# A change to a kernel

A Trainium2 kernel in raw Bass. Each change is traced through the code before it is run; then its result is given, and at the end why.

## The inputs

From the reference program:

~~~python
kernel_name = 'mk_flamingo_gated_d1_seqx_r4_f0c29f'
~~~

The reference program's inputs, by name, type and shape:

~~~text
x: float32 [64, 128, 512]
ctx_2048: float32 [64, 128, 512]
g_xattn: float32 [1]
g_ffn: float32 [1]
L0_xattn_Wh: float32 [4, 128, 128]
L0_xattn_wg_w: float32 [512, 512]
L0_xattn_wo_w: float32 [512, 512]
L0_xattn_gn_gamma: float32 [512]
L0_xattn_gn_beta: float32 [512]
L0_ffn_gate_w: float32 [1408, 512]
L0_ffn_up_w: float32 [1408, 512]
L0_ffn_down_w: float32 [512, 1408]
L0_ffn_gate_s: float32 [1408]
L0_ffn_up_s: float32 [1408]
L0_ffn_down_s: float32 [512]
~~~

## The kernel

This version passes the check below. Parts that the changes do not touch are left out, as marked.

~~~python
import numpy as np
import concourse.bass as bass
from concourse import mybir
from contextlib import ExitStack
B, S, D, H, HD, NI = 64, 128, 512, 4, 128, 11
INTER = NI * 128
NG = B // 4
LATE = B - 6
NS = 6
NP = (NG - NS) // 2
UP = 256.0
SEMAPHORES = (
# ... lines 13 to 15 left out
    + ["wys", "wyl", "x2s", "x2l"]
    + ["sres", "wld0", "wld1"]
    + ["ones", "eps", "rs", "rs2", "cthi", "ctlo", "sadd", "p15"]
    + ["wq0", "wq1", "wq2", "sst", "gst"]
    + ["p1", "p2", "p3", "p4", "p5", "p6", "p7", "p1c", "p5c", "sa", "sb", "oph", "hsh"]
    + ["sand", "opt", "opl", "oplp", "hsl", "u2", "c12", "c21", "c22", "ha", "hb"]
    + ["G", "tbx", "tbw", "tb2", "z", "v", "w", "lows", "o", "wo", "gm", "um", "dn"]
    + ["tbxh", "tbwh", "tb2h", "scaledhi", "whhi", "cthf", "zhi", "vev", "wev", "vhi", "wohi", "tg", "si", "hhi"]
    + ["st", "mv", "xn", "tbxe", "tbwe", "tb2e", "scaledlo", "whlo", "ctlf", "zlo", "acc", "and", "xlo", "lowm"]
    + ["ad", "ahi", "alo", "flag", "vlo", "wolo", "nm", "nr", "aff", "wm", "wylo", "wyb", "x2b", "x1", "st2", "mv2", "nm2", "xn2", "ds", "h", "hlo"]
    + ["mass", "bound", "lim"]
    + ["oe", "of", "gs", "top", "topd", "all", "inv", "dpk", "dmv"])
class Program:
    def __init__(self, engine, s):
        self.engine, self.s, self.seen = engine, s, {}
    def wait_ge(self, name, value):
        if self.seen.get(name, 0) < value:
            self.seen[name] = value
            self.engine.wait_ge(self.s[name], value)
RSTDS = 4 + B // 2 - 2
def xm(u, i):
    return 4 * u - 4 + i + 1
def xsplit(u, i):
# ... lines 39 to 47 stand in the diff
        return SECOND.get(event, -1)
    if q == 3:
        return 3 + HALVES[event] + (3 if HALVES[event] >= 6 else 0)
    return 5 * (q - 4) + 11 + HALVES[event]
def pairs_at(event, half):
    return [q for q in range(2, B // 2) if half_of(q, event) == half]
def residues(of, j=0):
    return {"gate": 8, "down": 14, "sums": 15 + j}[of]
PARTS = [(0, 0, 5), (1, 0, 5), (0, 5, 9), (1, 5, 9), (0, 9, NI), (1, 9, NI)] + [(i, *part) for i in range(2, 8) for part in ((0, 5), (5, NI))]
def parts_with(m, i, unit):
    n = [k for k, (tile, first, end) in enumerate(PARTS) if tile == i and first <= unit < end][0]
    return len(PARTS) * m + n + 1
def slot_free(p, n):
    g, j = divmod(n, 15)
    if j < 11:
        p.wait_ge("h", 11 * g + j + 1)
    else:
        p.wait_ge("oe", 4 * g + j - 11 + 1)
def gated_layer(nc, x, x_t, ctx_t, wh, wh_t, wg, wo, gate_t, up_t, down_t, cols, rows, decay, eye, out):
    f32, f32r, u32, i32 = mybir.dt.float32, mybir.dt.float32r, mybir.dt.uint32, mybir.dt.int32
    f16, bf16, u16 = mybir.dt.float16, mybir.dt.bfloat16, mybir.dt.uint16
    ALU = mybir.AluOpType
    ACT = mybir.ActivationFunctionType
    AX = mybir.AxisListType
    stack = ExitStack()
    with stack:
# ... lines 74 to 96 left out
        for i in range(2):
            placed(f"wyt{i}", [128, 4, 256])
        wyt = [over(f"wy_part{i}", f"wyt{i}", 0, [128, 4, 256], f16) for i in range(2)]
# ... lines 100 to 127 left out
        xr = placed("xr", [128, 8, 512])
# ... lines 129 to 195 left out
        wo_v = wo.rearrange("(k p) n -> p k n", p=128)
        chunks = [(src[128 * k:128 * k + 128, :], dst[:, k, :])
                  for first in range(2) for src, dst in ((gate_t, gate), (up_t, up)) for k in (first, first + 2)]
# ... lines 199 to 237 left out
        def wyt_of(t):
            if t in (1, 3):
                return wyt_first
            return [w[:, :, 128 * (t % 2):128 * (t % 2) + 128] for w in wyt]
        def wt_of(q):
            return xbuf[:, :, :].rearrange("p t (k n) -> p (t k) n", n=256) if q == 1 else raw[:, 2:4, :].rearrange("p t (k n) -> p (t k) n", n=256)
# ... lines 244 to 247 left out
        def turned_y(q):
            return turned[0] if q % 2 == 0 else turned_odd[0]
# ... lines 250 to 256 left out
        def _(e):
# ... lines 258 to 280 left out
                e.dma_start(dst, src).then_inc(s[f"wld{c % 2}"], 16)
            def w_store(t):
                p.wait_ge("wev", t + 1)
                e.dma_start(w_s[t // 4, :, t % 4, :], tmp[:, t % 2, :]).then_inc(s[f"wst{t % 2}"], 16)
            def low_load(c, half):
                n = 2 * c + half
                p.wait_ge("and", n)
                at = 1408 * (c - 8) + 704 * half
                e.dma_start(stg[:, :], down_flat[:, at:at + 704]).then_inc(s["lowld"], 16)
            def v_load(q):
                if q:
                    p.wait_ge("vlo", q)
                else:
                    p.wait_ge("ctlo", ctl(NG - 1, 1))
                p.wait_ge("vst0", 16 * (q + 1))
                p.wait_ge("vst1", 16 * (q + 1))
                e.dma_start(raw[:, 0:2, :], v_s[:, 2 * q:2 * q + 2, :]).then_inc(s["vld"], 16)
            def w_load(q):
                if q == 0:
                    p.wait_ge("ctlo", ctl(NG - 1, 3))
                elif q == 1:
                    p.wait_ge("sst", 64)
                    p.wait_ge("sand", 16)
# ... lines 304 to 310 stand in the diff
            def down_load(i):
                if i == 0:
                    p.wait_ge("w", B)
                    p.wait_ge("v", B)
                    p.wait_ge("ad", 1)
                rows = slice(384 * i, min(384 * i + 384, INTER))
                e.dma_start(down[:, 3 * i:min(3 * i + 3, NI), :], down_t[rows, :].rearrange("(i p) n -> p i n", p=128)).then_inc(s["dld"], 16)
            def x_again(q):
                if q >= 2:
                    p.wait_ge(f"x1s{q % 2}", 16 * (q // 2))
                else:
                    p.wait_ge("mv", 2 * q + 62)
                    if q:
                        p.wait_ge("ad", 1)
                e.dma_start(xr[:, 2 * (q % 2):2 * (q % 2) + 2, :], x_v[:, 2 * q:2 * q + 2, :]).then_inc(s[f"xa{q % 2}"], 16)
            def x1_store(q):
                p.wait_ge("x1", 2 * q + 2)
                e.dma_start(x1_s[:, 2 * q:2 * q + 2, :], xr[:, 2 * (q % 2):2 * (q % 2) + 2, :]).then_inc(s[f"x1s{q % 2}"], 16)
            def residual(q):
                p.wait_ge(f"x1s{q % 2}", 16 * (q // 2 + 1))
                if q >= 2:
                    p.wait_ge(f"out{q % 2}", 16 * (q // 2))
                else:
                    p.wait_ge("alo", 1)
                e.dma_start(xr[:, 4 + 2 * (q % 2):6 + 2 * (q % 2), :], x1_s[:, 2 * q:2 * q + 2, :]).then_inc(s[f"res{q % 2}"], 16)
            def out_store(q):
                p.wait_ge("of", 2 * q + 2)
                e.dma_start(out_v[:, 2 * q:2 * q + 2, :], xr[:, 4 + 2 * (q % 2):6 + 2 * (q % 2), :]).then_inc(s[f"out{q % 2}"], 16)
            def y_out(q):
                p.wait_ge("wyb", 2 * q - 2)
                if q > 3:
                    p.wait_ge("wyl", 64 * (q - 3))
                e.dma_start(wy_s[q % 2].rearrange("t p n -> p t n"), tbuf).then_inc(s["wys"], 16)
            def x2_out(q):
                p.wait_ge("x2b", 2 * q - 2)
                e.dma_start(x2_s[q].rearrange("t p n -> p t n"), xbuf[:, :, :]).then_inc(s["x2s"], 16)
# ... lines 347 to 352 left out
            def weights_copy(o, k):
                src, first = {G1: (gate, 0), G2: (gate, 2), U2: (up, 2)}[o]
                p.wait_ge("sres", residues("gate"))
                e.dma_start(ws_s[:, :, k, o, :].rearrange("j p n -> p j n"),
                            src[:, first + k, :].rearrange("p (j n) -> p j n", n=128)).then_inc(s["gst"], 16)
            def weights_in(n):
# ... lines 359 to 362 left out
                    p.wait_ge("o", B // 2)
                if n == 1:
                    p.wait_ge("wylo", B // 2 - 2)
                    p.wait_ge("vlo", B // 2)
                if n == 2:
                    p.wait_ge("x1s0", 16 * (B // 4))
                    p.wait_ge("x1s1", 16 * (B // 4))
                if n >= 3:
                    p.wait_ge("p4", n - 2)
                    p.wait_ge("sres", residues("sums", n - 3))
                e.dma_start(wbuf[n % 3][:, :, :, :], ws_s[n % NI]).then_inc(s[f"wq{n % 3}"], 16)
            def pair_in(q):
                p.wait_ge("x2s", 16 * (q - 1))
                if q < 2 * NS + 4:
                    p.wait_ge("wo", B)
                else:
                    p.wait_ge("opl", 5 * ((q - 2 * NS) // 4))
                to = fb if q % 4 < 2 else fa
                blocks_in(x2_s[q], to[:, q % 2, :, :], "x2l")
            def blocks_in(scratch, dst, name):
                src = scratch.rearrange("t (u r) (c a j) -> a r c (t u) j", u=4, c=4, a=4)
                for a in range(4):
                    to = dst[32 * a:32 * a + 32, :, :].rearrange("r c (x j) -> r c x j", j=32)
# ... lines 386 to 392 stand in the diff
                if q > 3:
                    p.wait_ge("tb2e", q + 1)
                blocks_in(x2_s[q], turned_x2(q), "x2l")
            e.dma_start(xr[:, 0, :], x_v[:, 0, :]).then_inc(s["xt0"], 16)
            e.dma_start(xr[:, 1, :], x_v[:, 1, :]).then_inc(s["xl0"], 16)
            e.dma_start(ident[:, :], eye).then_inc(s["xt2"], 16)
            e.dma_start(xr[:, 2, :], x_v[:, 2, :]).then_inc(s["xt1"], 16)
            e.dma_start(xr[:, 3, :], x_v[:, 3, :]).then_inc(s["xl1"], 16)
            e.dma_start(wh_first[0], wh_t.rearrange("h e d -> e h d")).then_inc(s["whr"], 16)
            for k in range(4):
                e.dma_start(tmp[:, k, :], wg[128 * k:128 * k + 128, :]).then_inc(s[f"wgr{k}"], 16)
            ct_load(0, 1)
            e.dma_start(wh_first[1], wh.rearrange("h d e -> d h e")).then_inc(s["whr2"], 16)
            ct_load(0, 0)
            x_load(2)
            xt_load(2)
            x_load(3)
            xt_load(3)
            ct_load(1, 0)
            ct_load(1, 1)
            p.wait_ge("wev", 2)
            x_load(4)
            xt_load(4)
# ... lines 416 to 423 left out
            for g in range(1, NG):
# ... lines 425 to 435 left out
                if not more:
                    p.wait_ge("xlo", xsplit(B // 2 - 1, 1))
                    w_load(0)
                    v_load(1)
                    w_load(1)
                    x_again(0)
# ... lines 442 to 453 left out
                else:
                    v_load(0)
# ... lines 456 to 466 left out
            x_again(1)
            v_load(2)
            w_store(LATE + 1)
            w_store(LATE + 2)
            v_load(3)
            w_store(LATE + 3)
            w_store(LATE + 4)
            w_store(LATE + 5)
            v_load(4)
            for i in range(4):
                down_load(i)
            for g in range(NS):
                for step in range(15):
                    n = 15 * g + step
                    if step == 0 and g:
                        out_store(2 * g - 1)
                    if step == 4:
                        residual(2 * g)
                        residual(2 * g + 1)
                    if n >= 14 and n <= 74 and (n - 14) % 12 == 0:
                        c = (n - 14) // 12
                        weights_copy((G1, G2, U2)[c // 2], c % 2)
                    for half in (2 * n, 2 * n + 1):
                        for q in pairs_at("x2_out", half):
                            x2_out(q)
                        for q in pairs_at("x1_out", half):
                            x1_store(q)
                        for q in pairs_at("y_out", half):
                            y_out(q)
# ... lines 496 to 513 stand in the diff
                            for q in range(4):
                                pair_in(2 * NS + q)
                        if step in (8, 9, 10):
                            weights_in(step - 8)
                    if step == 13:
                        out_store(2 * g)
            out_store(2 * NS - 1)
            for m in range(NP):
                q = 2 * NS + 4 * m
                for j in range(NI):
                    n = NI * m + j
                    if j == 2 and m:
                        out_store(q - 1)
                    if j == 6:
                        residual(q)
                        residual(q + 1)
                    if n and j and n + 2 < NI * NP:
                        weights_in(n + 2)
                    if j == NI - 1 and m + 1 < NP:
                        weights_in(n + 3)
                    if j in (2, 4, 6, 8) and m + 1 < NP:
                        pair_in(q + 3 + j // 2)
                out_store(q)
# ... lines 537 to 548 left out
        def _(e):
            p = Program(e, s)
            def xt_hi(t):
                p.wait_ge("tbx", t + 1)
                e.copy(xt_to(t, 0), bank_x(t)).then_inc(s["tbxh"])
            def x_hi(u, half):
# ... lines 555 to 557 left out
                e.copy(unit_to(u, 0, half), unit(u, half)).then_inc(s["tbxh"])
            def ct_hi(g, h):
# ... lines 560 to 562 left out
                e.copy(ct[g % 2][0][:, h, :], raw[:, h, :]).then_inc(s["cthf"])
            def z_hi(n):
                p.wait_ge("z", n + 1)
                e.copy(zt[:, 0, n % 4, :], pz[n % 2]).then_inc(s["zhi"])
            def ct_first(h):
                p.wait_ge(f"ct{h // 2}", 16)
                e.copy(ct[0][0][:, h, :], raw[:, h, :]).then_inc(s["cthf"])
# ... lines 570 to 579 left out
            def v_out(t):
# ... lines 581 to 585 left out
                e.copy(tmp[:, 2 + t % 2, :].rearrange("p (h n) -> p h n", h=4), ps[t % 2][:, :, 0, :]).then_inc(s["vev"])
# ... lines 587 to 599 left out
            def v_hi(q):
# ... lines 601 to 607 left out
                e.copy(vs_of(q)[0], raw[:, 0:2, :]).then_inc(s["vhi"])
# ... lines 609 to 624 left out
            def affine(dst, src):
# ... lines 626 to 628 left out
            def y_affine(t):
                p.wait_ge("inv", 5)
                p.wait_ge("tbw", t + 1)
                if t >= 2:
                    p.wait_ge("wm", t - 1)
                affine(tile_of(turned[0], t), bank_y(t))
            def y_pair_affine(q):
                p.wait_ge("wyl", 64 * (q - 1))
                affine(turned_y(q), turned_y(q))
            def wy_hi(t):
                p.wait_ge("wm", t + 1)
                if t == 1:
                    p.wait_ge("v", B)
                elif t:
                    p.wait_ge("wo", t - 1)
                e.copy(wyt_of(t)[0][:, :, :], tile_of(wt_of(t // 2), t)).then_inc(s["tbwh"])
            def norm2_pair(q):
                for t in (2 * q, 2 * q + 1):
                    p.wait_ge("nm2", q - 1)
                    if t >= 6:
                        p.wait_ge("x2b", t - 5)
                    else:
                        p.wait_ge("tb2", t - 1)
                    e.activation(xn[:, t % 2, :], xr[:, t % 4, :], ACT.Identity, bias=nm2[:, t % 8:t % 8 + 1],
                                 scale=rs2[:, t % 8:t % 8 + 1]).then_inc(s["xn2"])
            def x2_hi(t):
                p.wait_ge("tb2", t + 1)
                e.copy(x2_to(t, 0), bank_y(t)).then_inc(s["tb2h"])
# ... lines 657 to 663 stand in the diff
                e.copy(x2_pair(q, 0), turned_x2(q)[:, :, :]).then_inc(s["tb2h"])
            def hidden_hi(m):
                p.wait_ge("h", m + 1)
                if m == 0:
                    p.wait_ge("w", B)
                e.copy(hid[0][m % 11], tmp[:, m % 3, :]).then_inc(s["hhi"])
            def operand_hi(m, k):
                o = (A1, B2, A2, T1, T2, T3, T4)[k]
                if k == 0 and m == 0:
                    p.wait_ge("um", NI * NS)
                elif k == 0:
                    p.wait_ge("p4", NI * m)
                if k == 0:
                    p.wait_ge("x2l", 64 * (2 * NS + 4 * m + 2))
                if k >= 3:
                    p.wait_ge("opt", 4 * m + {T1: 1, T3: 2, T2: 3, T4: 4}[o])
                e.copy(split(o, 0), before_split(o)).then_inc(s["oph"])
            def p1_copy(n):
                p.wait_ge("p1", n + 1)
                if n >= 2:
                    p.wait_ge("c21", n - 1)
                e.copy(p1b[n % 2][:, :], bank_p1[n % 2]).then_inc(s["p1c"])
            def p5_copy(n):
# ... lines 687 to 689 left out
                e.copy(p5b[n % 2][:, :], bank_p5[n % 2]).then_inc(s["p5c"])
# ... lines 691 to 702 left out
            def split_hi(m, part):
# ... lines 704 to 708 left out
                else:
                    p.wait_ge("wo", B)
                    p.wait_ge("wylo", B // 2 - 2)
                    p.wait_ge("tb2e", 2 + 2 * NS)
                    p.wait_ge("x2s", 16 * (B // 2 - 2))
                e.copy(hsp[t % 2][0][:, i0:i1, :], hall[:, i0:i1, 128 * i:128 * i + 128]).then_inc(s["hsh"])
            def down_pack(i):
                if i == 0:
                    p.wait_ge("dld", 64)
                    p.wait_ge("o", 4)
                    p.wait_ge("wo", 4)
                e.copy(down_first[:, 3 * i:min(3 * i + 3, NI), :], down[:, 3 * i:min(3 * i + 3, NI), :].bitcast(bf16)[:, :, 1::2]).then_inc(s["dpk"])
# ... lines 721 to 751 left out
            e.copy(whs[:, 0, :, :], wh_first[1]).then_inc(s["whhi"])
# ... lines 753 to 776 left out
            for g in range(1, NG):
# ... lines 778 to 790 left out
                else:
                    v_hi(0)
# ... lines 793 to 836 left out
            v_hi(1)
# ... lines 838 to 843 left out
            v_hi(2)
# ... lines 845 to 850 left out
            v_hi(3)
# ... lines 852 to 857 left out
            def attention(half):
                for q in pairs_at("hi", half):
                    wy_pair_hi(q)
                for q in pairs_at("v_hi", half):
                    if q + 1 < B // 2:
                        v_hi(q + 1)
                for q in pairs_at("normal", half):
                    y_normal(2 * q)
                    y_normal(2 * q + 1)
                for q in pairs_at("affine", half):
                    y_pair_affine(q)
                for q in pairs_at("norm2", half):
# ... lines 870 to 908 left out
        def _(e):
            p = Program(e, s)
            def stats(t):
# ... lines 912 to 920 left out
            def norm(t):
# ... lines 922 to 925 left out
                e.tensor_scalar(xn[:, t % 2, :], xr[:, t % 4, :], mv[:, t % 8, 0:1], rs[:, t % 8:t % 8 + 1],
                                ALU.subtract, ALU.mult).then_inc(s["xn"])
            def xt_lo(t):
                p.wait_ge("tbxh", t + 1)
                e.tensor_tensor(xt_to(t, 1), bank_x(t), xt_to(t, 0), ALU.subtract).then_inc(s["tbxe"])
            def normal(u, steps=(0, 1)):
                p.wait_ge("tbx", u + 3)
                p.wait_ge(f"xt{(u - 2) % 3}", 16 * ((u - 2) // 3 + 2))
                for i in steps:
                    op, value = ((ALU.subtract, ptb[:, 0:2, :]), (ALU.mult, ptb[:, 2:4, :]))[i]
# ... lines 936 to 940 left out
            def z_lo(n):
                p.wait_ge("zhi", n + 1)
                e.tensor_tensor(zt[:, 1, n % 4, :], pz[n % 2], f(zt[:, 0, n % 4, :]), ALU.subtract).then_inc(s["zlo"])
# ... lines 944 to 959 left out
            def wg_lo(k):
                p.wait_ge("scaledhi", k + 2)
                e.scalar_tensor_tensor(wgs[1][:, k, :], tmp[:, k, :], lim[:, 5:6], wgs[0][:, k, :], ALU.mult, ALU.subtract).then_inc(s["scaledlo"])
# ... lines 963 to 969 left out
            def scale_tops():
                p.wait_ge("cols", 16)
                scales = colsb[:, 0:2 * NI].rearrange("p (c i) -> p c i", c=2)
                affine = colsb[:, 2 * NI + 2:2 * NI + 10].rearrange("p (c k) -> p c k", c=2)
                e.scalar_tensor_tensor(mags[:, :, :], scales, -1.0, scales, ALU.mult, ALU.max).then_inc(s["all"])
# ... lines 975 to 977 left out
                e.scalar_tensor_tensor(gb[:, :, :], affine, -1.0, affine, ALU.mult, ALU.max).then_inc(s["all"])
# ... lines 979 to 981 left out
                e.scalar_tensor_tensor(gb[:, 0, :], gb[:, 0, :], D ** 0.5, gb[:, 1, :], ALU.mult, ALU.add).then_inc(s["all"])
                p.wait_ge("all", 22)
                e.tensor_tensor(gb[:, 0, :], gb[:, 0, :], wo_lim[:, 0, :], ALU.mult).then_inc(s["all"])
# ... lines 985 to 989 left out
            def scale_powers():
# ... lines 991 to 993 left out
                e.scalar_tensor_tensor(inv[:, 0:2], inv[:, 4:6], 4.0, inv[:, 6:8], ALU.mult, ALU.mult).then_inc(s["all"])
                e.tensor_scalar(inv[:, 10:11], inv[:, 8:9], inv[:, 9:10], lim[:, 4:5], ALU.mult, ALU.mult).then_inc(s["all"])
                p.wait_ge("all", 27)
                e.tensor_tensor(inv[:, 2:3], inv[:, 0:1], inv[:, 1:2], ALU.mult).then_inc(s["all"])
# ... lines 998 to 1001 left out
                e.tensor_scalar(inv[:, 11:12], inv[:, 10:11], D * 2.0 ** -14, None, ALU.mult).then_inc(s["all"])
# ... lines 1003 to 1007 left out
                affine = colsb[:, 2 * NI + 2:2 * NI + 10].rearrange("p (c k) -> p c k", c=2)
                factors = wo_lim[:, 0:1, :].broadcast_to((128, 2, 4))
                e.scalar_tensor_tensor(gb[:, :, :], affine, inv[:, 13:14], factors, ALU.mult, ALU.mult).then_inc(s["inv"])
# ... lines 1011 to 1029 left out
            def v_lo(q):
                p.wait_ge("vhi", q + 1)
                e.tensor_tensor(vs_of(q)[1], raw[:, 0:2, :], f(vs_of(q)[0]), ALU.subtract).then_inc(s["vlo"])
# ... lines 1033 to 1038 left out
            def wo_lo(k):
                p.wait_ge("wohi", 2 * k + 2)
                e.scalar_tensor_tensor(wos[1][k], wo_from(k), wo_lim[:, 1, k:k + 1], wos[0][k], ALU.mult, ALU.subtract).then_inc(s["wolo"])
            def wg_top(k):
                e.tensor_reduce(wg_max[:, k:k + 1], wgs[0][:, k, :], AX.X, ALU.max, apply_absolute_value=True).then_inc(s["lim"])
            def y_stats(t):
                p.wait_ge("o", t // 2 + 1)
                e.bn_stats(st[:, t % 4, :], po[:, :, t % 2, :]).then_inc(s["st"])
                p.wait_ge("st", B + t + 1)
                e.bn_aggr(mv[:, t % 8, :], st[:, t % 4, :]).then_inc(s["mv"])
            def y_normal(t):
                p.wait_ge("rs", RSTDS + t + 1)
                p.wait_ge("mv", B + t + 1)
                if t >= 2:
                    p.wait_ge("tbw", t - 1)
                e.tensor_scalar(nbuf[:, t % 2, :].rearrange("p (a n) -> p a n", a=2), po[:, :, t % 2, :],
                                mv[:, t % 8, 0:1], rs[:, t % 8:t % 8 + 1], ALU.subtract, ALU.mult).then_inc(s["nr"])
            yb_read = [("vst1", 16 * (B // 2))]
            def y_blocks(t):
                p.wait_ge("nr", t + 1)
                if t >= 6:
                    p.wait_ge("wys", 16 * (t // 2 - 2))
                else:
                    p.wait_ge("alo", 1)
                e.transpose(tbuf[:, t % 2, :], nbuf[:, t % 2, :]).then_inc(s["wyb"])
            def wy_mul(t):
                p.wait_ge("aff", t + 1)
                p.wait_ge(f"wl{t // 2 % 2}", 16)
                wt = tile_of(wt_of(t // 2), t)
                e.tensor_tensor(wt, wt, tile_of(turned[0], t), ALU.mult).then_inc(s["wm"])
# ... lines 1069 to 1075 stand in the diff
                                ALU.subtract).then_inc(s["tbwe"])
            def x1(t):
                p.wait_ge("wo", t + 1)
                p.wait_ge(f"xa{t // 2 % 2}", 16 * (t // 4 + 1))
                p.wait_ge("inv", 6)
                e.scalar_tensor_tensor(xr[:, t % 4, :], py(t), tgx[:, 0:1], xr[:, t % 4, :], ALU.mult, ALU.add).then_inc(s["x1"])
            def stats2(t):
                p.wait_ge("x1", t + 1)
                e.bn_stats(st2[:, t % 4, :], xr[:, t % 4, :]).then_inc(s["st2"])
                p.wait_ge("st2", t + 1)
                e.bn_aggr(mv2[:, t % 8, :], st2[:, t % 4, :]).then_inc(s["mv2"])
            def norm2(t):
                p.wait_ge("rs2", t + 1)
                p.wait_ge("mv2", t + 1)
                p.wait_ge("x1", t + 1)
                if t >= 2:
                    p.wait_ge("tb2", t - 1)
                e.tensor_scalar(xn[:, t % 2, :], xr[:, t % 4, :], mv2[:, t % 8, 0:1], rs2[:, t % 8:t % 8 + 1],
                                ALU.subtract, ALU.mult).then_inc(s["xn2"])
            def x2_lo(t):
                p.wait_ge("tb2h", t + 1)
                e.tensor_tensor(x2_to(t, 1), bank_y(t), x2_to(t, 0), ALU.subtract).then_inc(s["tb2e"])
            def x2_blocks(t):
                p.wait_ge("xn2", t + 1)
# ... lines 1100 to 1102 left out
            def x2_pair_lo(q):
                p.wait_ge("tb2h", q + 3)
                e.tensor_tensor(x2_pair(q, 1), turned_x2(q)[:, :, :], x2_pair(q, 0), ALU.subtract).then_inc(s["tb2e"])
            def combine(m, k):
                a1, a2, b1, b2 = fa[:, :, 0:2, :], fa[:, :, 2:4, :], fb[:, :, 0:2, :], fb[:, :, 2:4, :]
                dst, x, y = ((a1, b1, a1), (b1, b2, b1), (b2, b2, a1), (a2, a2, b2))[k]
                p.wait_ge("opl", 5 * m + 1)
                if k >= 2:
                    p.wait_ge("oplp", 2 * m + k - 1)
                p.wait_ge("opt", 4 * m + k)
                p.wait_ge("x2l", 64 * (2 * NS + 4 * m + 2))
                e.tensor_tensor(dst, x, y, ALU.subtract).then_inc(s["opt"])
            def operand_lo(m, k):
                o = (A1, B2, A2, T1, T2, T3, T4)[k]
                p.wait_ge("oph", 7 * m + k + 1)
                e.tensor_tensor(split(o, 1), before_split(o), split(o, 0), ALU.subtract).then_inc(s["oplp" if k in (1, 2) else "opl"])
            def prepare_beside(m, i):
                if i == 0:
                    operand_lo(m, 0)
                if i == 1:
                    combine(m, 0)
                if i == 2:
                    operand_lo(m, 1)
                if i == 3:
                    operand_lo(m, 3)
                    combine(m, 1)
                if i == 4:
                    combine(m, 2)
                if i == 5:
                    operand_lo(m, 2)
                    operand_lo(m, 4)
                if i == 6:
                    operand_lo(m, 5)
            def prepare(m, stage):
                if stage == 0:
                    operand_lo(m, 0)
# ... lines 1139 to 1146 stand in the diff
                    combine(m, 3)
                if stage == 3:
                    operand_lo(m, 6)
            def u2(n):
                p.wait_ge("p6", n + 1)
                p.wait_ge("p1c", n + 1)
                if n:
                    p.wait_ge("c12", n)
                else:
                    p.wait_ge("um", NI * NS)
                e.tensor_tensor(u2b[:, :], bank_p6[n % 2], p1b[n % 2][:, :], ALU.add).then_inc(s["u2"])
            def c12(n):
                p.wait_ge("p3", n + 1)
                p.wait_ge("u2", n + 1)
                if n:
                    p.wait_ge("sb", n)
                e.tensor_tensor(c12b[:, :], bank_p5[n % 2], u2b[:, :], ALU.add).then_inc(s["c12"])
            def c22(n):
                p.wait_ge("p7", n + 1)
                p.wait_ge("p15", n + 1)
                if n:
                    p.wait_ge("hb", n)
                e.tensor_tensor(c22b, bank_p6[n % 2], p5b[n % 2][:, :], ALU.add).then_inc(s["c22"])
# ... lines 1170 to 1179 left out
            def hidden_of(n, src, gates, half, name):
                j = n % NI
                p.wait_ge("dmv", 6)
                e.scalar_tensor_tensor(hall[:, j, 512 * half:512 * half + 512], src, colsb[:, NI + j:NI + j + 1], gates,
                                       ALU.mult, ALU.mult).then_inc(s[name])
# ... lines 1185 to 1195 left out
            def hidden(g, j):
# ... lines 1197 to 1200 left out
                e.scalar_tensor_tensor(tmp[:, m % 3, :], banks[2 * (n % 2) + 1], colsb[:, NI + j:NI + j + 1], tmp[:, m % 3, :],
                                       ALU.mult, ALU.mult).then_inc(s["h"])
            def finish(t):
# ... lines 1204 to 1206 left out
                e.tensor_tensor(yb, down_bank(t), ds[:, :], ALU.mult).then_inc(s["oe"])
# ... lines 1208 to 1210 left out
                e.tensor_tensor(xr[:, 4 + t % 4, :], xr[:, 4 + t % 4, :], yb, ALU.add).then_inc(s["of"])
            stats(0)
            stats(1)
            norm(0)
            stats(2)
            norm(1)
            stats(3)
# ... lines 1218 to 1227 left out
            e.scalar_tensor_tensor(gs_[1][:, :, :].rearrange("p h n -> p (h n)"), banks[0], lim[:, 1:2],
                                   gs_[0][:, :, :].rearrange("p h n -> p (h n)"), ALU.mult, ALU.subtract).then_inc(s["scaledlo"])
# ... lines 1230 to 1235 left out
            stats(4)
            stats(5)
            p.wait_ge("whhi", 1)
            e.tensor_tensor(whs[:, 1, :, :], wh_first[1], f(whs[:, 0, :, :]),
                            ALU.subtract).then_inc(s["whlo"])
            stats(6)
            z_lo(2)
            stats(7)
            z_lo(3)
            normal(2)
            v_acc(0)
            normal(3)
            v_acc(1)
            stats(8)
            stats(9)
            v_acc(2)
            v_acc(3)
            for g in range(1, NG):
# ... lines 1254 to 1256 left out
                if more:
                    normal(2 * g + 2, (0,))
                z_lo(4 * g + 2)
                z_lo(4 * g + 3)
                if more:
                    normal(2 * g + 2, (1,))
                if g == 14:
                    low_weights(11, 1)
                if g == 1:
                    stats(10)
                    stats(11)
                if more and g - 1 in (7, 8, 9, 10, 12, 13, 14):
                    low_sums(*((0, 1), (0, 3), (1, 1), (1, 3), (2, 1), (2, 3), (3, 2))[(7, 8, 9, 10, 12, 13, 14).index(g - 1)])
                if n + 4 < B:
                    stats(n + 4)
# ... lines 1272 to 1275 left out
                if not more:
                    v_lo(0)
# ... lines 1278 to 1281 left out
                normal(2 * g + 3)
                if n + 5 < B:
                    stats(n + 5)
# ... lines 1285 to 1295 left out
                if n + 6 < B:
                    stats(n + 6)
# ... lines 1298 to 1302 left out
                if n + 7 < B:
                    stats(n + 7)
# ... lines 1305 to 1313 left out
            e.scalar_tensor_tensor(xr[:, 7, :].rearrange("p (h n) -> p h n", h=4), acc, lim[:, 0:1],
                                   xr[:, 3, :].rearrange("p (h n) -> p h n", h=4), ALU.mult, ALU.mult).then_inc(s["ad"])
            p.wait_ge("ad", 1)
            e.scalar_tensor_tensor(xr[:, 7, :], xr[:, 7, :], -1.0, xr[:, 7, :], ALU.mult, ALU.max).then_inc(s["ad"])
# ... lines 1318 to 1320 left out
            e.scalar_tensor_tensor(a_sb[1][:, :], xr[:, 7, :], 1.0, f(a_sb[0][:, :]), ALU.max,
                                   ALU.subtract).then_inc(s["alo"])
# ... lines 1323 to 1327 left out
            y_stats(0)
            y_stats(1)
            y_normal(0)
            v_lo(1)
            y_normal(1)
            wy_mul(0)
            y_stats(2)
            wy_lo(0)
            y_stats(3)
            y_normal(2)
            wy_mul(1)
            y_normal(3)
            wy_lo(1)
            p.wait_ge("tg", 1)
            e.tensor_tensor(tgx[:, :], tg[:, 0:1], inv[:, 12:13], ALU.mult).then_inc(s["inv"])
            x1(0)
            wy_mul(2)
            stats2(0)
            wy_lo(2)
            v_lo(2)
            wy_mul(3)
            norm2(0)
            x1(1)
            wy_lo(3)
            stats2(1)
            x1(2)
            stats2(2)
            norm2(1)
            x2_lo(0)
            x1(3)
            stats2(3)
# ... lines 1359 to 1367 stand in the diff
            p.wait_ge("tg", 1)
            p.wait_ge("inv", 1)
            e.tensor_scalar(ds[:, :], ds[:, :], tg[:, 1:2], inv[:, 3:4], ALU.mult, ALU.mult).then_inc(s["ds"])
            e.tensor_scalar(colsb[:, 0:NI], colsb[:, 0:NI], 1.0 / UP, None, ALU.mult).then_inc(s["gs"])
            p.wait_ge("inv", 2)
            e.tensor_scalar(colsb[:, NI:2 * NI], colsb[:, NI:2 * NI], inv[:, 2:3], 1.0 / UP, ALU.mult, ALU.mult).then_inc(s["gs"])
            for g in range(NS):
                for step in range(15):
                    if 1 <= step <= 11:
                        hidden(g, step - 1)
                    if step == 0 and g:
                        finish(4 * g - 1)
                    if step >= 12:
                        finish(4 * g + step - 12)
                    if g + 1 < NS and step == 11:
# ... lines 1383 to 1394 stand in the diff
                        for q in pairs_at("mul", half):
                            wy_pair_mul(q)
                        for q in pairs_at("v_lo", half):
                            if q + 1 < B // 2:
                                v_lo(q + 1)
                        for q in pairs_at("blocks", half):
                            y_blocks(2 * q)
                            y_blocks(2 * q + 1)
                        for q in pairs_at("stats", half):
                            y_stats(2 * q)
                            y_stats(2 * q + 1)
                        for q in pairs_at("x1", half):
                            for t in (2 * q, 2 * q + 1):
                                x1(t)
                                stats2(t)
            for m in range(NP):
                t = 4 * NS + 8 * m
                finish(t - 1)
                if m:
                    combine(m, 3)
                for j in range(NI):
                    n = NI * m + j
                    if j:
# ... lines 1418 to 1434 left out
        def _(e):
            p = Program(e, s)
            powers = [0]
            def power(dst, var, eps, name, scale=None):
                if scale is None:
                    e.tensor_scalar(dst, var, eps, None, ALU.add).then_inc(s["eps"])
                else:
                    e.tensor_scalar(dst, var, eps, scale, ALU.add, ALU.mult).then_inc(s["eps"])
# ... lines 1443 to 1445 left out
            def minus_mean(dst, mean, std, name):
                e.tensor_tensor(dst, mean, std, ALU.mult).then_inc(s["eps"])
                powers[0] += 1
                p.wait_ge("eps", powers[0])
                e.tensor_scalar(dst, dst, -1.0, None, ALU.mult).then_inc(s[name])
            def rstd(t):
# ... lines 1452 to 1459 left out
            def x_lo(u, half):
                p.wait_ge("tbxh", 4 + xsplit(u, half))
                e.tensor_tensor(unit_to(u, 1, half), unit(u, half), unit_to(u, 0, half), ALU.subtract).then_inc(s["xlo"])
            def ct_lo(g, h):
# ... lines 1464 to 1466 left out
                e.tensor_tensor(ct[g % 2][1][:, h, :], raw[:, h, :], f(ct[g % 2][0][:, h, :]), ALU.subtract).then_inc(s["ctlo"])
# ... lines 1468 to 1472 left out
                p.wait_ge("mv", B + 2 * q + 2)
                power(rs[:, i:i + 2], mv[:, i:i + 2, 1], 1e-3, "rs")
                p.wait_ge("rs", RSTDS + q + 3)
                minus_mean(nm[:, i:i + 2], mv[:, i:i + 2, 0], rs[:, i:i + 2], "nm")
            def rstd2(t):
                p.wait_ge("mv2", t + 1)
                power(rs2[:, t % 8:t % 8 + 1], mv2[:, t % 8, 1:2], 1e-5, "rs2", UP ** -2)
            def rstd2_pair(q):
                i = 2 * q % 8
                p.wait_ge("mv2", 2 * q + 2)
                power(rs2[:, i:i + 2], mv2[:, i:i + 2, 1], 1e-5, "rs2", UP ** -2)
                p.wait_ge("rs2", q + 3)
                minus_mean(nm2[:, i:i + 2], mv2[:, i:i + 2, 0], rs2[:, i:i + 2], "nm2")
            def ct_split(g, h):
                p.wait_ge(f"ct{h // 2}", 16 * (g + 1))
                if g >= 2:
                    p.wait_ge("v", 4 * g - 4)
                hi, lo = ct[g % 2][0][:, h, :], ct[g % 2][1][:, h, :]
                e.tensor_copy(hi, raw[:, h, :]).then_inc(s["cthi"])
                p.wait_ge("cthi", ctl(g, h))
                e.tensor_tensor(lo, raw[:, h, :], f(hi), ALU.subtract).then_inc(s["ctlo"])
            def ct_first(h):
                p.wait_ge("cthf", h + 1)
# ... lines 1496 to 1502 stand in the diff
                cols = (slice(0, 768), slice(768, INTER))[half]
                g1, g2, u1, u2 = [f(w[:, i, cols]).rearrange("p (j n) -> p j n", n=128)
                                  for w, i in ((gate, k), (gate, 2 + k), (up, k), (up, 2 + k))]
                to = [sums[u % 2][:, 0:(6, 5)[half], o, :] for o in range(4)]
                p.wait_ge("wld0", 32 * (k + 1))
                p.wait_ge("wld1", 32 * (k + 1))
                p.wait_ge("G", 1)
                p.wait_ge("whlo", 1)
                if u >= 2:
                    p.wait_ge("sst", 16 * (u - 1))
                    p.wait_ge("sand", 4 * (u - 1))
                p.wait_ge("sadd", n)
                x, y, op = ((u1, u2, ALU.add), (to[0], g1, ALU.subtract), (g1, u1, ALU.subtract), (g2, to[1], ALU.subtract))[o]
                e.tensor_tensor(to[o], x, y, op).then_inc(s["sadd"])
            def residue(part):
                e.tensor_tensor(lower(part), part, upper(part), ALU.subtract).then_inc(s["sres"])
            def weights_residue(c):
                p.wait_ge("sadd", 8 + 8 * (c // 4))
                p.wait_ge("and", 2 * c + 2)
                p.wait_ge("all", 2 * c + 2)
                residue(chunks[c][1])
            def down_residue(i):
                p.wait_ge("dld", 64)
                residue(down[:, 2 * i:min(2 * i + 2, NI), :].rearrange("p i n -> p (i n)"))
            def sums_residue(n):
                p.wait_ge(f"wq{n % 3}", 16 * (n // 3 + 1))
                whole = wbuf[n % 3][:, :, :, :].rearrange("p k o n -> p k (o n)")
                low, high = [wbuf[n % 3][:, :, :, :].rearrange("p k o n -> p (k o n)").bitcast(dt).rearrange("p (k m) -> p k m", k=2)
                             [:, :, 256 * S1 + first::2] for dt, first in ((f16, 0), (bf16, 1))]
                e.tensor_tensor(low, whole[:, :, 128 * S1:], high, ALU.subtract).then_inc(s["sres"])
# ... lines 1533 to 1536 left out
            def operand_lo(m, k):
                o = (A1, B2, A2)[k]
                p.wait_ge("oph", 7 * m + k + 1)
                e.tensor_tensor(split(o, 1), before_split(o), split(o, 0), ALU.subtract).then_inc(s["oplp"])
            def split_lo(m, part):
# ... lines 1542 to 1544 left out
                e.tensor_tensor(hsp[t % 2][1][:, i0:i1, :], hall[:, i0:i1, 128 * i:128 * i + 128],
                                hsp[t % 2][0][:, i0:i1, :], ALU.subtract).then_inc(s["hsl"])
            def hidden_lo(m):
                p.wait_ge("hhi", m + 1)
                e.tensor_tensor(hid[1][m % 11], tmp[:, m % 3, :], hid[0][m % 11], ALU.subtract).then_inc(s["hlo"])
# ... lines 1550 to 1553 left out
            rstd(0)
            rstd(1)
            rstd(2)
            rstd(3)
# ... lines 1558 to 1608 left out
            rstd2(0)
            rstd2(1)
            rstd2(2)
            rstd2(3)
            y_rstd_pair(2)
            def attention(half):
                for q in pairs_at("rstd", half):
                    y_rstd_pair(q)
                for q in pairs_at("lo", half):
                    wy_pair_lo(q)
                for q in pairs_at("rstd2", half):
# ... lines 1620 to 1651 left out
        def _(e):
# ... lines 1653 to 1748 left out
            def x2_t(t):
                p.wait_ge("xn2", t + 1)
# ... lines 1751 to 1755 left out
            def wo_mm(t, ks):
                if 0 in ks:
                    p.wait_ge("tbwe", t + 1)
                    p.wait_ge("wolo", 12)
                    p.wait_ge(*{0: ("wev", LATE + 1), 1: ("wev", LATE + 2)}.get(t, ("x1", t - 1)))
                for k in ks:
                    last = three(py(t), [q[:, k, :] for q in wyt_of(t)], [q[k] for q in wos], k, 4)
                if 3 in ks:
                    last.then_inc(s["wo"])
            def wo_pair(q):
                p.wait_ge("tbwh", q + 3)
                p.wait_ge(*{2: ("tb2e", 4)}.get(q, ("x1", 2 * q)))
# ... lines 1768 to 1771 left out
                p.wait_ge("wylo", q - 1)
                for t in (2 * q, 2 * q + 1):
                    for k in range(4):
                        last = e.matmul(py(t), wyt_of(t)[1][:, k, :], wos[0][k], start=False, stop=(k == 3))
                    last.then_inc(s["wo"])
# ... lines 1777 to 1791 left out
            def attention(half):
                for q in pairs_at("o", half):
                    o(q)
                for q in pairs_at("wo", half):
# ... lines 1796 to 1820 left out
            def down_mm(exact, g, t):
# ... lines 1822 to 1831 left out
                for first, end in ((0, NI - 1), (NI - 1, NI)) if t == 0 else ((0, NI),):
                    if end == NI:
                        p.wait_ge("hlo", 11 * g + 11)
                    for part in range(2):
                        if part and end == NI:
                            attention(2 * n + 1)
                        for i in range(first, end):
# ... lines 1839 to 1886 left out
            def down_of(exact, t):
                if t < 4 * NS + 2:
                    p.wait_ge("x1", B)
# ... lines 1890 to 1897 left out
                for runs in ((((0, 5),), ((5, 9),), ((9, NI),)) if tile < 2 else (((0, 5), (5, NI)),)):
# ... lines 1899 to 1901 left out
                    for part in range(2):
                        for first, end in runs:
                            for i in range(first, end):
# ... lines 1905 to 2046 left out
            before = dict(p.seen)
# ... lines 2048 to 2059 left out
def kernel(x, ctx_2048, g_xattn, g_ffn, L0_xattn_Wh, L0_xattn_wg_w, L0_xattn_wo_w, L0_xattn_gn_gamma, L0_xattn_gn_beta,
# ... lines 2061 to 2067 left out
    c = {k: _np.asarray(v) for k, v in dict(
        x=x, ctx=ctx_2048, gx=g_xattn, gf=g_ffn, wh=L0_xattn_Wh, wg=L0_xattn_wg_w, wo=L0_xattn_wo_w,
        gamma=L0_xattn_gn_gamma, beta=L0_xattn_gn_beta, gw=L0_ffn_gate_w, uw=L0_ffn_up_w, dw=L0_ffn_down_w,
        gs=L0_ffn_gate_s, us=L0_ffn_up_s, ds=L0_ffn_down_s).items()}
    arrays = {
# ... lines 2073 to 2078 left out
        "in_wo": laid(c["wo"]),
# ... lines 2080 to 2096 left out
~~~

## The check

Each version is built for the chip and then run in the instruction-level simulator with its race detector on. The run must end, and the outputs must be finite and agree with the reference within bounds. A version can fail by a data race, a semaphore race, a deadlock, NaN or inf, wrong values, a read of memory that it has not written, or a refusal by the build. The simulator fills memory that was never written with NaN and refuses most reads of bytes that still belong to an earlier tile.

## Change 1, to the kernel above

~~~diff
--- before.py
+++ after.py
@@ -39,9 +39,9 @@
     return 2 * u - 4 + i + 1
 def ctl(g, h):
     return 4 * g + h - 1
-HALVES = dict(o=0, stats=0, rstd=0, v_hi=1, normal=2, v_lo=2, blocks=3, v_load=3, y_out=4, y_in=6, w_load=7, affine=9, mul=10,
-              x_again=11, hi=11, lo=11, wo=14, x1=14, rstd2=14, x1_out=16, norm2=17, blocks2=18, x2_out=19)
-SECOND = dict(blocks=0, y_out=1, y_in=3, w_load=4, affine=9, mul=11, x_again=9, hi=12, lo=12, wo=15, x1=15, rstd2=15, x1_out=17, norm2=17,
+HALVES = dict(o=0, stats=0, rstd=0, v_hi=1, normal=2, v_lo=2, blocks=3, v_load=3, y_out=4, y_in=6, w_load=6, affine=9, mul=10,
+              x_again=8, hi=11, lo=11, wo=14, x1=14, rstd2=14, x1_out=16, norm2=17, blocks2=18, x2_out=19)
+SECOND = dict(blocks=0, y_out=1, y_in=3, w_load=0, affine=9, mul=11, x_again=9, hi=12, lo=12, wo=15, x1=15, rstd2=15, x1_out=17, norm2=17,
               blocks2=18, x2_out=20)
 def half_of(q, event):
     if q == 2:
@@ -304,7 +304,7 @@
                 elif q == 2:
                     p.wait_ge("tbwe", 2)
                 else:
-                    p.wait_ge("wylo", q - 2)
+                    p.wait_ge("wm", q + 2)
                 p.wait_ge("wst0", 32 * (q // 2 + 1))
                 p.wait_ge("wst1", 32 * (q // 2 + 1))
                 e.dma_start(wt_of(q), w_s[q // 2, :, :, 256 * (q % 2):256 * (q % 2) + 256]).then_inc(s[f"wl{q % 2}"], 16)
@@ -386,7 +386,7 @@
                     e.dma_start(to, src[a]).then_inc(s[name], 16)
             def y_in(q):
                 p.wait_ge("wys", 16 * (q - 1))
-                p.wait_ge("wm", q + 1 if q > 3 else 4)
+                p.wait_ge(*(("wylo", q - 3) if q > 3 else ("wm", 4)))
                 blocks_in(wy_s[q % 2], turned_y(q), "wyl")
             def x2_in(q):
                 p.wait_ge("x2s", 16 * (q - 1))
@@ -496,18 +496,18 @@
                         for q in pairs_at("v_load", half):
                             if 2 < q < B // 2 - 2:
                                 v_load(q + 2)
-                        for q in pairs_at("y_in", half):
-                            y_in(q)
                         for q in pairs_at("w_load", half):
                             w_load(q)
                         for q in pairs_at("x_again", half):
                             x_again(q)
+                        for q in pairs_at("y_in", half):
+                            y_in(q)
                     if g == 0 and step == 1:
                         x1_store(0)
                         x1_store(1)
-                    if g + 1 < NS and step == (7 if g else 10):
+                    if g + 1 < NS and step == (2 if g else 10):
                         x2_in(2 * g + 2)
-                    if g + 1 < NS and step == (9 if g else 13):
+                    if g + 1 < NS and step == (5 if g else 13):
                         x2_in(2 * g + 3)
                     if g == NS - 1:
                         if step == 6:
@@ -657,7 +657,7 @@
             def wy_pair_hi(q):
                 p.wait_ge("wm", q + 3)
                 p.wait_ge("wo", 2 * q if q > 2 else 3)
-                e.copy(wyt[0][:, :, :], wt_of(q)).then_inc(s["tbwh"])
+                e.copy(wyt[0][:, :, :], turned_y(q)[:, :, :]).then_inc(s["tbwh"])
             def x2_pair_hi(q):
                 p.wait_ge("x2l", 64 * (q - 1))
                 p.wait_ge("um", 11 * (q // 2))
@@ -1069,7 +1069,7 @@
             def wy_pair_mul(q):
                 p.wait_ge("aff", q + 3)
                 p.wait_ge(f"wl{q % 2}", 16 * (q // 2 + 1))
-                e.tensor_tensor(wt_of(q), wt_of(q), turned_y(q)[:, :, :], ALU.mult).then_inc(s["wm"])
+                e.tensor_tensor(turned_y(q)[:, :, :], wt_of(q), turned_y(q)[:, :, :], ALU.mult).then_inc(s["wm"])
             def wy_lo(t):
                 p.wait_ge("tbwh", t + 1)
                 e.tensor_tensor(wyt_of(t)[1][:, :, :], tile_of(wt_of(t // 2), t), wyt_of(t)[0][:, :, :],
@@ -1139,8 +1139,6 @@
                     combine(m, 0)
                 if stage == 1:
                     operand_lo(m, 3)
-                    combine(m, 1)
-                    combine(m, 2)
                 if stage == 2:
                     operand_lo(m, 4)
                     operand_lo(m, 5)
@@ -1359,9 +1357,9 @@
             norm2(2)
             x2_lo(1)
             norm2(3)
+            y_stats(4)
             x2_lo(2)
             x2_lo(3)
-            y_stats(4)
             y_stats(5)
             v_lo(3)
             p.wait_ge("rows", 16)
@@ -1383,12 +1381,16 @@
                         x2_pair_lo(2 * g + 2)
                     if g + 1 < NS and step == (13 if g else 14):
                         x2_pair_lo(2 * g + 3)
+                    if g == NS - 1 and step == 13:
+                        combine(0, 1)
+                        combine(0, 2)
                     if g == NS - 1 and step >= 11:
                         prepare(0, step - 11)
                     if g == NS - 1 and step >= 12:
                         down_move(2 * step - 24)
                         down_move(2 * step - 23)
-                    for half in (30 * g + 2 * step, 30 * g + 2 * step + 1):
+                    first = 30 * g + 2 * step
+                    for half in (first - 1, first, first + 1)[step not in (1, 11):2 if step in (0, 10) else 3]:
                         for q in pairs_at("blocks2", half):
                             x2_blocks(2 * q)
                             x2_blocks(2 * q + 1)
@@ -1496,7 +1498,7 @@
                 e.tensor_tensor(ct[0][1][:, h, :], raw[:, h, :], f(ct[0][0][:, h, :]), ALU.subtract).then_inc(s["ctlf"])
             def wy_pair_lo(q):
                 p.wait_ge("tbwh", q + 3)
-                e.tensor_tensor(wyt[1][:, :, :], wt_of(q), wyt[0][:, :, :], ALU.subtract).then_inc(s["wylo"])
+                e.tensor_tensor(wyt[1][:, :, :], turned_y(q)[:, :, :], wyt[0][:, :, :], ALU.subtract).then_inc(s["wylo"])
             def weight_sums(n):
                 u, o = divmod(n, 4)
                 k, half = divmod(u, 2)
~~~

### Trace

1. The hunks, in diff order.
 - Tables: `w_load` moves 7→6 (SECOND 4→0) and `x_again` 11→8. These are issue positions on the Sync queue.
 - `w_load(q)`, q≥3, waits `wm` q+2 instead of `wylo` q-2; it writes `raw[:, 2:4]`.
 - `y_in(q)`, q>3, waits `wylo` q-3 instead of `wm` q+1; it writes `turned_y(q)`.
 - Sync loop: `y_in` is issued after `w_load` and `x_again`; `x2_in` moves to steps 2 and 5 for g≥1.
 - `wy_pair_hi`, `wy_pair_mul`, `wy_pair_lo`: the product now lies in `turned_y(q)`.
 - `combine(0,1)` and `combine(0,2)` leave `prepare` stage 1 and run at step 13.
 - `y_stats(4)` moves ahead of `x2_lo(2)`.
 - Vector halves are regrouped by a slice.

2. Product moved into `turned_y`. Who still reads the weight tile when `w_load(q)` overwrites it? `wt_of(q)` for q≥2 is always `raw[:, 2:4, :]`. After the change its only pair reader is `wy_pair_mul`. `wm` counts four single tiles and then one per pair, so pair q gives q+3 and pair q-1 gives q+2. `w_load(3)` waits 5, which is pair 2's multiply. `w_load(4)` waits 6, pair 3's. `w_load(2)` keeps `tbwe` 2, the last reader of tiles 0 and 1. This closes. The operands are the same two tensors with the same shapes as before, in SBUF, on Vector, Scalar and GpSimd.

3. Reuse of `turned_y`. It alternates on q%2, so `y_in(q)` must follow the split of pair q-2. `wylo` is 1 after pair 2, so pair q-2 gives q-3. `y_in(4)` waits 1 and `y_in(5)` waits 2. `wy_pair_lo` itself waits `tbwh` q+3, so the Scalar copy has read too. `y_in(2)` and `y_in(3)` keep `wm` 4. Closed.

4. Do the new Sync waits stall for ever? For q≥4 an event has half 5(q-4)+11+offset. `w_load(4)` is at half 17 and needs `wm` 6: the multiply of pair 3 is at 3+10+3=16. `y_in(4)` is at 17 and needs the `lo` of pair 2, at 12. For middle q the multiply of q-1 falls at q's offset 5, before 6. The supplier is earlier in each case.

5. The slice `[step not in (1, 11):2 if step in (0, 10) else 3]`. Step 0 gives (first,). Step 1 gives (first-1, first, first+1). Step 2 gives (first, first+1). Steps 10 and 11 repeat the pattern. Every half runs once and in order; halves 30g+1 and 30g+21 come after `hidden(g,0)` and `hidden(g,10)`. Those halves are 1 mod 5, so for q≥4 they hold `mul` and `stats`. The Scalar order around them is left out, so the stall question stays open at that point, with no printed sign of a cycle.

6. `x2_in` earlier. `x2_out(4)` is at half 30 (g=1 step 0) and `x2_in(4)` at g=1 step 2. `x2_out(5)` is at half 35 (step 2) and `x2_in(5)` at step 5. Later ones have more room: `x2_out(2g+2)` is at 10g+20 against 30g+4. The wait `tb2e` q+1 is pair q-2's low split, issued in the preceding g. Closed.

7. `combine(0,1)` and `(0,2)` still precede `operand_lo(0,4)`, whose Scalar copy needs `opt` 3, and `combine(0,3)`. `opt` stays in sequence. `y_stats(4)` needs only `o` 3; the PE order that provides it is left out.

8. `x_again` earlier: who reads the `xr` slots it overwrites? `x_again(q)` writes `xr[:, 2 * (q % 2):2 * (q % 2) + 2, :]`, the slots of pair q-2. Its one wait is `p.wait_ge(f"x1s{q % 2}", 16 * (q // 2))`, the completed x1 store of pair q-2. Is that store the last reader? It is not: the Scalar `norm2_pair(q-2)` runs `e.activation(xn[:, t % 2, :], xr[:, t % 4, :], ...)` and reads those slots.

9. Real numbers, q=4. `norm2` of pair 2 is at SECOND 17 on Scalar and reads `xr` slots 0 and 1 (t=4, 5). `x1_store(2)` is at half 17 on Sync. `x_again(4)` was at 11+11=22 and is now at 11+8=19; it writes slots 0 and 1. `x2_out(2)` is at SECOND 20 and waits `x2b` 2: `x2_blocks(4)` and `(5)`, which wait `xn2`, the increment of that activation. Before the change Sync had passed this wait at half 20 and so had the reader's completion by half 22. Now `x_again(4)` is issued one half ahead of it.

10. Does another Sync wait up to half 19 cover the read?
 - `v_load(7)` at half 19 waits `vlo` 7, hence `v_hi(6)` at Scalar half 17. In `attention` the `v_hi` loop stands before `norm2`, so it proves nothing about it.
 - `w_load(4)` and `y_in(4)` at 17 rest on `wm` 6 and `wylo` 1, whose Scalar suppliers are earlier than half 17's `norm2`.
 - `y_out(5)` is at 11+5+4=20, too late. `x1_store(3)` is at 22.
 - `residual` (step 4) and `x1_store(0)`, `(1)` come before step 8. `x2_in(2)` is at step 10.
 - `x1s0` 32 comes from stores that wait on `x1` alone, a Vector increment.
None covers it.

11. Other trips. q=5: `x_again` at 24, `norm2(3)` at 3+17+3=23, `x2_out(3)` at 25. q=6: 29 against `x2_out(4)` at 30. The general form is offset 8 against x2_out(q-2) at q's offset 9. q=3 (half 14) closes: pair 1's `norm2(2)` and `norm2(3)` ran on Vector in the prelude, and `w_load(3)` at half 12 already waited on a later Vector multiply. So the gap starts at q=4 and repeats. The Trainium skill's SBUF page says engine and DMA ports are separate, so nothing in hardware delays the DMA write; only a semaphore orders it.

12. Weighing. The move of the product into `turned_y` is fully re-synchronised. The earlier `x_again` loses the ordering that came through `x2_out`: a DMA write to `xr` and a Scalar read of the same bytes with no chain of waits between them. That holds on every schedule for a race detector, even where timing happens to be kind. The unseen Scalar and PE orders leave a smaller chance of a stall. The forecast is a data race.

Verdict before the run: it fails with a data race (chance of passing: 12 in 100).

### Result

The version failed with a data race.

~~~text
RaceCondition: Single-core race (core 0)
WRITE(xr) without proper synchronization with prior op READ(xr) which is Activation instruction #547, but this WRITE is only synchronized with Activation instructions through #544. The current op is SDMA packets on HWDGE queue of SP (qSPDynamicHW) engines 0,1,2,3,4,5,6,7,8,9,10,11,12,13,14,15 (#193 on engine 0).
Prior Instruction I-2751 : ACT Activation wait:S[s_x2b]>=1 out=[dt.float32@xn_set:[[1024, 128], [1, 512]]] in=[dt.float32@xr_set+1024:[[4096, 128], [1, 512]], dt.float32@nm2_set+6:[[8, 128], [1, 1]], dt.float32@rs2_set+6:[[8, 128], [1, 1]], 0] func=ActivationFunctionType.Identity  update:S[s_xn2]++1
Current Instruction I-522 :  SP DMACopy wait:S[s_x1s1]>=32 out=[dt.float32@xr_set+1024:[[4096, 128], [1, 1024]]] in=[dt.float32@in_x_set+5120:[[32768, 128], [1, 1024]]] queue=qSPDynamicHW mode=Copy oob_is_err=True cce_op=AluOpType.bypass single_packet=False ant_dge_precooked=True  update:S[s_xa1]+=16
~~~

## Trying a fix

Steps 8 and 11 found it: source offset 5120 makes I-522 `x_again(5)`, which writes `xr` slots 2 and 3 after `s_x1s1` 32 alone; I-2751 is `norm2_pair(3)`, t=6. The repair needs `xn2` 2q-2, keeping the earlier issue.

~~~diff
--- before.py
+++ after.py
@@ -319,4 +319,5 @@
                 if q >= 2:
                     p.wait_ge(f"x1s{q % 2}", 16 * (q // 2))
+                    p.wait_ge("xn2", 2 * q - 2)
                 else:
                     p.wait_ge("mv", 2 * q + 62)
~~~

`xn2` counts one per tile from tile 0, so 2q-2 is both normalisations of pair q-2; for q=5 it is 8, past t=6 and t=7. From q=4 the supplier stands one or two halves before `x_again`, so Sync should not wait on itself. The risks are a Scalar order in left-out lines that closes a cycle, and a second race from the moved product or regrouped halves. Both look smaller than the cure. Chance of passing: 80 in 100.

The patched version passed the check.

The run confirms that the `xn2` wait orders the load after the Scalar read, with no stall; a chip was not tried. The patch cures the fault and keeps offset 8 and the product in `turned_y`, but `x_again` may now hold Sync until that pair is normalised. For q=2 and 3 the prelude's Vector norms were already ordered. Offset 9 is another place: the same half issues `x2_out(q-2)` first. It was not run alone.

## Why change 1 failed

A write into a reused slot has to be ordered after every read of the old bytes; the message reports that this one was not. Before the change Sync reached `x_again(5)` at half 27, after `x2_out(3)` at 25, whose `x2b` wait carried the Scalar read. The Trainium skill's DMA page says that a semaphore wait for a DMA is made on the issuing sequencer before dispatch; Sync had made none that follows this read, so on a chip raw x could be normalised in place of x1.

The trace in hindsight. The forecast's cause is the right one. Step 8 decided it with the lone `x1s` wait and the Scalar reader, and step 11's halves 24, 23 and 25 for q=5 hold.

Step 10 is false in "so it proves nothing about it" and "None covers it": `v_load(7)` waits `vlo` 7, and `v_lo(6)` at Vector half 18 follows `x2_blocks(4)` and `(5)`, which wait `xn2` 5 and 6 in that half. So `x_again(4)` is ordered, and step 11's "So the gap starts at q=4" is false as well: it starts at q=5, where `v_lo(7)` at half 23 precedes the blocks of pair 3 at 24.

Steps 5 and 7 left the Scalar and PE order open; the patched version's pass settles the stall doubt for the simulator.

To carry over. When a DMA load into a reused buffer is issued earlier, list every reader of the old bytes and follow the waits already passed on that queue, through other engines too, trip by trip. A store's completion shows that the store has read, not that a later engine has.
